# Rework of the statistics waits on VectorE and of the GpSimd operand copies, with new semaphore counts, in the attention and FFN phases

A Trainium2 kernel in raw Bass, reviewed for correctness before it was run.

## The reference

~~~python
import numpy as np
import jax
import jax.numpy as jnp
def _softmax(x, axis=-1):
    return jax.nn.softmax(x, axis=axis)
def _gelu(x):
    return jax.nn.gelu(x, approximate=True)
def _silu(x):
    return jax.nn.silu(x)
def _sigmoid(x):
    return jax.nn.sigmoid(x)
def _layernorm(x, axis=-1, eps=1e-05):
    m = jnp.mean(x, axis=axis, keepdims=True)
    v = jnp.var(x, axis=axis, keepdims=True)
    return (x - m) / jnp.sqrt(v + eps)
def _scatter_add(tgt, idx, src, axis=0):
    return tgt.at[idx].add(src)
def _segment_sum(src, seg, n):
    return jax.ops.segment_sum(src, seg, n)
kernel_name = 'mk_vit_tower_postln_d1_tok_img2048_r4_3fd0f7'
def setup_inputs(seed: int=0):
    np.random.seed(seed)
    _w = jnp.asarray
    def _rec_inputs():
        import jax
        import jax.numpy as jnp
        _rk = jax.random.key(seed)
        x = -0.00178296 + 0.498989 * jax.random.normal(jax.random.fold_in(_rk, 1), (16, 256, 64, 2), jnp.float32)
        return x
    x = _rec_inputs()
    def _L0_tok_setup():
        import jax, jax.numpy as jnp
        import numpy as np
        H, N, CCH, LLEN = (256, 64, 1, 512)
        key = jax.random.key(seed)
        k1, k2 = jax.random.split(key, 2)
        log_dt = jax.random.uniform(k1, (H,), jnp.float32, float(np.log(0.001)), float(np.log(0.1)))
        C = 0.5 * jax.random.normal(k2, (CCH, H, N, 2), jnp.float32)
        log_w_real = jnp.full((H, N), float(np.log(0.5)), jnp.float32)
        w_imag = jnp.broadcast_to(np.pi * jnp.arange(N, dtype=jnp.float32), (H, N)) + jnp.zeros((H, N), jnp.float32)
        return {'C': C, 'log_dt': log_dt, 'log_w_real': log_w_real, 'w_imag': w_imag, 'L': LLEN}
    _L0_tok_all = _L0_tok_setup()
    _L0_tok_in = {k: v for k, v in _L0_tok_all.items() if k in ('log_dt', 'log_w_real', 'w_imag')}
    del _L0_tok_all
    def _L0_attn_setup():
        import jax, jax.numpy as jnp
        import numpy as np
        NUM_HEADS = 16
        LN_EPS = 1e-05
        def _rope(x):
            S, D = (x.shape[-2], x.shape[-1])
            rot = D // 2
            inv_freq = 1.0 / 10000.0 ** (jnp.arange(0, rot, 2, dtype=jnp.float32) / rot)
            ang = jnp.arange(S, dtype=jnp.float32)[:, None] * inv_freq[None, :]
            ang = jnp.repeat(ang, 2, axis=-1)
            cos, sin = (jnp.cos(ang), jnp.sin(ang))
            xr, xp = (x[..., :rot], x[..., rot:])
            x1, x2 = (xr[..., 0::2], xr[..., 1::2])
            rot_half = jnp.stack((-x2, x1), axis=-1).reshape(xr.shape)
            xr = xr * cos + rot_half * sin
            return jnp.concatenate([xr, xp], axis=-1)
        key = jax.random.key(seed)
        k1, k2, k3 = jax.random.split(key, 3)
        B, S, D = (4, 512, 512)
        X = jax.random.normal(k1, (B, S, D), dtype=jnp.float32)
        ln_w = jnp.ones((D,), dtype=jnp.float32)
        ln_b = jnp.zeros((D,), dtype=jnp.float32)
        W_in = jax.random.normal(k2, (D, 3 * D), dtype=jnp.float32) * 0.02
        W_out = jax.random.normal(k3, (D, D), dtype=jnp.float32) * 0.02
        return {'X': X, 'ln_w': ln_w, 'ln_b': ln_b, 'W_in': W_in, 'W_out': W_out}
    _L0_attn_all = _L0_attn_setup()
    _L0_attn_in = {k: v for k, v in _L0_attn_all.items() if k in ('ln_w', 'ln_b', 'W_in', 'W_out')}
    del _L0_attn_all
    def _L0_ffn_setup():
        import jax, jax.numpy as jnp
        import numpy as np
        EPS = 1e-08
        def _rmsnorm(x, g):
            return g * (x * jax.lax.rsqrt(jnp.mean(x * x, axis=-1, keepdims=True) + EPS))
        def _act_quant(x):
            scale = 127.0 / jnp.clip(jnp.max(jnp.abs(x), axis=-1, keepdims=True), 0.0001, None)
            y = jnp.clip(jnp.round(x * scale), -128, 127) / scale
            return x + jax.lax.stop_gradient(y - x)
        def _ternary_quant(w):
            s = jnp.mean(jnp.abs(w))
            wq = jnp.round(jnp.tanh(w / (s + EPS))) * jnp.arctanh(s)
            return w + jax.lax.stop_gradient(wq - w)
        def _linear_bit(x, w, g):
            xq = _act_quant(_rmsnorm(x, g))
            wq = _ternary_quant(w)
            return jnp.einsum('bsd,od->bso', xq, wq)
        key = jax.random.key(seed)
        k = jax.random.split(key, 4)
        B, S, D, H = (4, 512, 512, 2048)
        std_up = float(np.sqrt(2.0 / (D + H)))
        std_dn = float(np.sqrt(2.0 / (H + D)))
        return {'x': jax.random.normal(k[0], (B, S, D), dtype=jnp.float32), 'w1': jax.random.normal(k[1], (H, D), dtype=jnp.float32) * std_up, 'g1': jnp.ones((D,), dtype=jnp.float32), 'w2': jax.random.normal(k[2], (H, D), dtype=jnp.float32) * std_up, 'g2': jnp.ones((D,), dtype=jnp.float32), 'w3': jax.random.normal(k[3], (D, H), dtype=jnp.float32) * std_dn, 'g3': jnp.ones((H,), dtype=jnp.float32)}
    _L0_ffn_all = _L0_ffn_setup()
    _L0_ffn_in = {k: v for k, v in _L0_ffn_all.items() if k in ('w1', 'g1', 'w2', 'g2', 'w3', 'g3')}
    del _L0_ffn_all
    return {'x': x, 'L0_tok_log_dt': _L0_tok_in['log_dt'], 'L0_tok_log_w_real': _L0_tok_in['log_w_real'], 'L0_tok_w_imag': _L0_tok_in['w_imag'], 'L0_attn_ln_w': _L0_attn_in['ln_w'], 'L0_attn_ln_b': _L0_attn_in['ln_b'], 'L0_attn_W_in': _L0_attn_in['W_in'], 'L0_attn_W_out': _L0_attn_in['W_out'], 'L0_ffn_w1': _L0_ffn_in['w1'], 'L0_ffn_g1': _L0_ffn_in['g1'], 'L0_ffn_w2': _L0_ffn_in['w2'], 'L0_ffn_g2': _L0_ffn_in['g2'], 'L0_ffn_w3': _L0_ffn_in['w3'], 'L0_ffn_g3': _L0_ffn_in['g3']}
def reference(x, L0_tok_log_dt, L0_tok_log_w_real, L0_tok_w_imag, L0_attn_ln_w, L0_attn_ln_b, L0_attn_W_in, L0_attn_W_out, L0_ffn_w1, L0_ffn_g1, L0_ffn_w2, L0_ffn_g2, L0_ffn_w3, L0_ffn_g3):
    import jax
    import jax.numpy as jnp
    def _L0_tok_ref(C, log_dt, log_w_real, w_imag, L):
        import jax, jax.numpy as jnp
        import numpy as np
        H, N, CCH, LLEN = (256, 64, 1, 512)
        dt = jnp.exp(log_dt)
        Cc = C[..., 0] + 1j * C[..., 1]
        w = -jnp.exp(log_w_real) + 1j * w_imag
        dtA = w * dt[:, None]
        K = dtA[:, :, None] * jnp.arange(L)
        Cm = Cc * (jnp.exp(dtA) - 1.0) / w
        K = jnp.einsum('chn,hnl->chl', Cm, jnp.exp(K))
        return 2 * K.real
    def _L0_attn_ref(X, ln_w, ln_b, W_in, W_out):
        import jax, jax.numpy as jnp
        import numpy as np
        NUM_HEADS = 16
        LN_EPS = 1e-05
        def _rope(x):
            S, D = (x.shape[-2], x.shape[-1])
            rot = D // 2
            inv_freq = 1.0 / 10000.0 ** (jnp.arange(0, rot, 2, dtype=jnp.float32) / rot)
            ang = jnp.arange(S, dtype=jnp.float32)[:, None] * inv_freq[None, :]
            ang = jnp.repeat(ang, 2, axis=-1)
            cos, sin = (jnp.cos(ang), jnp.sin(ang))
            xr, xp = (x[..., :rot], x[..., rot:])
            x1, x2 = (xr[..., 0::2], xr[..., 1::2])
            rot_half = jnp.stack((-x2, x1), axis=-1).reshape(xr.shape)
            xr = xr * cos + rot_half * sin
            return jnp.concatenate([xr, xp], axis=-1)
        B, S, D = X.shape
        H = NUM_HEADS
        Dh = D // H
        mu = jnp.mean(X, axis=-1, keepdims=True)
        var = jnp.mean(jnp.square(X - mu), axis=-1, keepdims=True)
        Xn = (X - mu) * jax.lax.rsqrt(var + LN_EPS) * ln_w + ln_b
        qkv = jnp.einsum('bsd,df->bsf', Xn, W_in)
        Q, K, V = jnp.split(qkv, 3, axis=-1)
        Q = Q.reshape(B, S, H, Dh).transpose(0, 2, 1, 3)
        K = K.reshape(B, S, H, Dh).transpose(0, 2, 1, 3)
        V = V.reshape(B, S, H, Dh).transpose(0, 2, 1, 3)
        Q, K = (_rope(Q), _rope(K))
        scores = jnp.einsum('bhqd,bhkd->bhqk', Q, K) / jnp.sqrt(jnp.float32(Dh))
        probs = jax.nn.softmax(scores, axis=-1)
        ctx = jnp.einsum('bhqk,bhkd->bhqd', probs, V)
        ctx = ctx.transpose(0, 2, 1, 3).reshape(B, S, D)
        out = jnp.einsum('bsd,df->bsf', ctx, W_out)
        return out + X
    def _L0_ffn_ref(x, w1, g1, w2, g2, w3, g3):
        import jax, jax.numpy as jnp
        import numpy as np
        EPS = 1e-08
        def _rmsnorm(x, g):
            return g * (x * jax.lax.rsqrt(jnp.mean(x * x, axis=-1, keepdims=True) + EPS))
        def _act_quant(x):
            scale = 127.0 / jnp.clip(jnp.max(jnp.abs(x), axis=-1, keepdims=True), 0.0001, None)
            y = jnp.clip(jnp.round(x * scale), -128, 127) / scale
            return x + jax.lax.stop_gradient(y - x)
        def _ternary_quant(w):
            s = jnp.mean(jnp.abs(w))
            wq = jnp.round(jnp.tanh(w / (s + EPS))) * jnp.arctanh(s)
            return w + jax.lax.stop_gradient(wq - w)
        def _linear_bit(x, w, g):
            xq = _act_quant(_rmsnorm(x, g))
            wq = _ternary_quant(w)
            return jnp.einsum('bsd,od->bso', xq, wq)
        swish = jax.nn.silu(_linear_bit(x, w1, g1))
        x_v = _linear_bit(x, w2, g2)
        h = swish * x_v
        return _linear_bit(h, w3, g3)
    h = _L0_tok_ref(x, L0_tok_log_dt, L0_tok_log_w_real, L0_tok_w_imag, 512)
    h = _layernorm(h + _L0_attn_ref(h, L0_attn_ln_w, L0_attn_ln_b, L0_attn_W_in, L0_attn_W_out), axis=-1)
    h = _layernorm(h + _L0_ffn_ref(h, L0_ffn_w1, L0_ffn_g1, L0_ffn_w2, L0_ffn_g2, L0_ffn_w3, L0_ffn_g3), axis=-1)
    return h
_drawn_inputs = setup_inputs
def setup_inputs(seed=0):
    import zlib
    import numpy as np
    out = dict(_drawn_inputs(seed))
    spreads = {'L0_tok_log_w_real': (-0.6931471824645996, 0.2),
     'L0_attn_ln_w': (1.0, 0.2),
     'L0_attn_ln_b': (0.0, 0.1),
     'L0_ffn_g1': (1.0, 0.2),
     'L0_ffn_g2': (1.0, 0.2),
     'L0_ffn_g3': (1.0, 0.2)}
    factors = {}
    for name, (base, spread) in spreads.items():
        noise = np.random.default_rng([zlib.crc32(name.encode()), seed]).standard_normal(out[name].shape)
        drawn = base * np.exp(spread * noise) if base else spread * noise
        out[name] = jnp.asarray(drawn.astype(out[name].dtype))
    for name, factor in factors.items():
        out[name] = (out[name] * factor).astype(out[name].dtype)
    return out
~~~

## The kernel before

This version passed the check below.

Parts that the change does not touch are left out, as marked.

~~~python
from contextlib import ExitStack
import numpy as np
import concourse.bass as bass
from concourse import mybir
F32 = mybir.dt.float32
F16 = mybir.dt.float16
I32 = mybir.dt.int32
ALU = mybir.AluOpType
ACT = mybir.ActivationFunctionType
AX = mybir.AxisListType
P = 128
B, S, D = 16, 256, 512
N = 64
HEADS, DH = 16, 32
HID = 2048
KD = D // P
LB = 8
LA = D // LB
MAGIC = 1.5 * 2.0 ** 23
TWO_PI = 2.0 * np.pi
LN_EPS = 1e-5
def shape_constants():
# ... lines 23 to 40 left out
    cols[:, 4] = 1.0
    rot = DH // 2
    inv_freq = (1.0 / np.float32(10000.0) ** (np.arange(0, rot, 2, dtype=np.float32) / np.float32(rot))).astype(np.float32)
    ang = (np.arange(S, dtype=np.float32)[:, None] * inv_freq[None, :]).astype(np.float32)
    cos = np.cos(ang.astype(np.float64)).reshape(P, 2, rot // 2)
    sin = np.sin(ang.astype(np.float64)).reshape(P, 2, rot // 2)
    rope = np.stack([cos, -sin, sin], 1)
    one_hot = np.zeros((HEADS, HEADS, S))
    one_hot[np.arange(HEADS), np.arange(HEADS)] = 1.0
    return {
        "c_mats": mats.astype(np.float32),
        "c_steps": np.broadcast_to(steps, (P, 3, 8)).astype(np.float32).copy(),
        "c_cols": cols.astype(np.float32),
        "c_rope": rope.astype(np.float32),
# ... lines 55 to 67 left out
def s4d_phase(nc, ps, X, mats, io):
    HC = 8
    STEPS = S // HC
    POOL_T = 1
    with ExitStack() as ctx:
        def sb(name, shape, dt=F32):
            return ctx.enter_context(nc.sbuf_tensor(name, shape, dt))
        def sem(name):
            return ctx.enter_context(nc.semaphore(name))
# ... lines 77 to 83 left out
        O = X[:].rearrange("p c t l -> p (c t l)").rearrange("p (c b g) -> p c b g", c=B, b=LB)
# ... lines 85 to 88 left out
        with ExitStack() as pre:
            def tmp(name, shape, dt=F32):
                return pre.enter_context(nc.sbuf_tensor(name, shape, dt))
# ... lines 92 to 104 left out
            SMALL_ANGLE = 23
            TABLE0 = SMALL_ANGLE + 19
            TABLE_OPS = 4
            with nc.Block() as block:
                @block.sync
                def _(sp):
                    sp.dma_start(mats[:], io["c_mats"]).then_inc(s_load, 16)
                    for hb in range(2):
                        sp.dma_start(wraw[:, 0, hb, :], io["L0_tok_w_imag"][hb * P:(hb + 1) * P, :]).then_inc(s_load, 16)
                        sp.dma_start(wraw[:, 1, hb, :], io["L0_tok_log_w_real"][hb * P:(hb + 1) * P, :]).then_inc(s_load, 16)
                    sp.dma_start(lg[:, 0, :], io["L0_tok_log_dt"].rearrange("(o h) -> o h", o=1).broadcast_to([P, S])).then_inc(s_load, 16)
                    sp.dma_start(steps[:], io["c_steps"]).then_inc(s_load, 16)
                    sp.dma_start(cols[:], io["c_cols"]).then_inc(s_load, 16)
# ... lines 118 to 177 left out
                def _(dve):
                    ch = Chain(dve, s_dve)
                    L = ch.link
# ... lines 181 to 195 left out
                    dt, al = ex[:, 0, :], ex[:, 1, :]
                    th, ang, rho, sin_, half, tanh_, turn, cm1, e1, nr, ni, den, g1, g2 = [x[:] for x in sm]
                    L(tt(th, wi[:], dt, ALU.mult))
                    L(ts(turn, th, 1 / TWO_PI, MAGIC, ALU.mult, ALU.add))
# ... lines 200 to 214 left out
                    dve.wait_ge(s_act, 5)
                    L(stt(out=cm1, in0=half, scalar=-2.0, in1=half, op0=ALU.mult, op1=ALU.mult))
                    L(ts(e1, tanh_, -1.0, 1.0, ALU.mult, ALU.add))
                    L(dve.reciprocal(e1, e1))
# ... lines 219 to 251 left out
        with ExitStack() as mn:
            def tmp(name, shape, dt=F32):
                return mn.enter_context(nc.sbuf_tensor(name, shape, dt))
# ... lines 255 to 261 left out
            with nc.Block() as block:
# ... lines 263 to 299 left out
                def _(pe):
                    def step(i, k, warm):
# ... lines 302 to 306 left out
                        for h in range(HC):
                            half = slice(LA * (h % 2), LA * (h % 2) + LA)
                            out = ps[half, k, (h // 2) * P:(h // 2) * P + P]
                            pe.matmul(out, rr[:, k, h, :], t1[:, k, h].rearrange("p c b -> p (c b)"), start=True, stop=False, skip_group_check=True)
                            ins = pe.matmul(out, rr[:, k, h, :], t2[:, k, h].rearrange("p c b -> p (c b)"), start=False, stop=True, skip_group_check=True)
# ... lines 312 to 346 left out
def attention_weights(nc, ps, io, wi_hi, wi_lo, wo_hi, wo_lo, bias, unq, uno):
    with ExitStack() as ctx:
        def sb(name, shape, dt=F32):
            return ctx.enter_context(nc.sbuf_tensor(name, shape, dt))
        def sem(name):
            return ctx.enter_context(nc.semaphore(name))
# ... lines 353 to 369 left out
        with nc.Block() as block:
# ... lines 371 to 397 left out
            def _(dve):
                ch = Chain(dve, w_chain)
                L = ch.link
# ... lines 401 to 430 left out
                    L(tt(wi_lo[:, k, :], wi[:, k, :], wi_hi[:, k, :], ALU.subtract))
                    dve.wait_ge(w_hi, 2 * k + 2)
                    L(tt(wo_lo[:, k, :], wo[:, k, :], wo_hi[:, k, :], ALU.subtract))
def attention_phase(nc, ps, X, mats, io):
    SCALE = 1.0 / float(np.sqrt(DH))
    ROT = DH // 2
    KM = 96
    with ExitStack() as ctx:
        def sb(name, shape, dt=F32):
            return ctx.enter_context(nc.sbuf_tensor(name, shape, dt))
        def sem(name):
            return ctx.enter_context(nc.semaphore(name))
        wi_hi, wi_lo = sb("wi_hi", [P, KD, 3 * D], F16), sb("wi_lo", [P, KD, 3 * D], F16)
        wo_hi, wo_lo = sb("wo_hi", [P, KD, D], F16), sb("wo_lo", [P, KD, D], F16)
        bias = sb("qkv_bias", [P, 3, D])
        unq, uno = sb("unq", [P, 1]), sb("uno", [P, 1])
        attention_weights(nc, ps, io, wi_hi, wi_lo, wo_hi, wo_lo, bias, unq[:], uno[:])
        rope = sb("rope", [P, 3, 2, ROT // 2])
        ident16 = sb("ident16", [P, P], F16)
        ones = sb("ones", [P, DH])
        half = sb("minus_half", [P, 2])
        xh = sb("xh", [P, 2, D])
        xT_hi, xT_lo = sb("xT_hi", [P, KD, S], F16), sb("xT_lo", [P, KD, S], F16)
        qk = sb("qk", [P, 2, 2, D])
        ro1, ro2 = sb("ro1", [P, 2, 2 * HEADS, ROT // 2, 2]), sb("ro2", [P, 2, 2 * HEADS, ROT // 2, 2])
        V = sb("V", [P, 2, D])
        qs = sb("qs", [P, 2, HEADS, 3, DH], F16)
        ks = sb("ks", [P, 2, HEADS, 3, DH], F16)
        QT, KT = sb("QT", [P, HEADS, S], F16), sb("KT", [P, HEADS, S], F16)
        mneg = sb("mneg", [P, 2, HEADS], F16)
        mrow = sb("mrow", [P, S], F16)
        PT = sb("PT", [P, 4, 2, 2, S])
        rinv = sb("rinv", [P, 2, S])
        cf = sb("cf", [P, 2, S])
        CT_hi, CT_lo = sb("CT_hi", [P, 4, S], F16), sb("CT_lo", [P, 4, S], F16)
        z = sb("z", [P, 2, D])
        st1, mv1, ve1, rs1, rx1 = (sb(n, s) for n, s in (("st1", [P, 2, 6]), ("mv1", [P, 2, 2]), ("ve1", [P, 2]), ("rs1", [P, 2]), ("rx1", [P, 2])))
        st2, mv2, ve2, rs2 = (sb(n, s) for n, s in (("st2", [P, 2, 6]), ("mv2", [P, 2, 2]), ("ve2", [P, 2]), ("rs2", [P, 2])))
        PAIRS = [slice(0, 2), slice(2, 4)]
        RING0, CTX0 = 4, 6
        a_const, a_set = sem("a_const"), sem("a_set")
        ring_full = [sem("ring_full0"), sem("ring_full1")]
        ring_free = [sem("ring_free0"), sem("ring_free1")]
        a_stat, a_pow1, a_rx, a_xh, a_xhi = (sem(n) for n in ("a_stat", "a_pow1", "a_rx", "a_xh", "a_xhi"))
        a_rope, a_hi, a_lo, a_dup = sem("a_rope"), sem("a_hi"), sem("a_lo"), sem("a_dup")
        a_max, a_red, a_mT, a_m1, a_mrow = sem("a_max"), sem("a_red"), sem("a_mT"), sem("a_m1"), sem("a_mrow")
        a_st, a_exp, a_pv, a_inv, a_ctx, a_chi, a_clo = (sem(n) for n in ("a_st", "a_exp", "a_pv", "a_inv", "a_ctx", "a_chi", "a_clo"))
        a_stat2, a_pow2, a_h = sem("a_stat2"), sem("a_pow2"), sem("a_h")
        def uses(cur, nxt, nn):
            order = []
# ... lines 481 to 487 left out
        PER = 18
# ... lines 489 to 502 left out
        def bank16(bank):
            return ps[:, bank, :].bitcast(F16)
        def run(eng, it):
            it(-1, False, True, True, False)
            it(0, True, True, True, False)
            with eng.Fori(1, B - 2) as c:
                it(c, True, True, True, True)
            it(B - 2, True, True, False, True)
            it(B - 1, True, False, False, True)
        with nc.Block() as block:
            @block.sync
            def _(sp):
                sp.dma_start(rope[:], io["c_rope"]).then_inc(a_const, 16)
                sp.dma_start(ident16[:], io["c_ident16"]).then_inc(a_const, 16)
                sp.dma_start(KT[KM:KM + HEADS, :, :], io["c_onehot"]).then_inc(a_const, 16)
            @block.gpsimd
            def _(pool):
                pool.memset(ones[:], 1.0).then_inc(a_set, 1)
                pool.memset(half[:], -0.5).then_inc(a_set, 1)
                pool.wait_ge(a_set, 2)
                pool.wait_ge(a_stat, 5)
                pool.tensor_tensor(rs1[:], ve1[:], half[:], ALU.pow).then_inc(a_pow1, 1)
                def it(c, cur, nxt, nn, prev):
                    if nxt:
                        for t in range(2):
                            pool.wait_ge(a_set, 2)
                            pool.wait_ge(a_hi, 4 * (c + 1) + 2 * t + 1)
                            pool.tensor_copy(qs[:, t, :, 2, :], qs[:, t, :, 0, :]).then_inc(a_dup, 1)
                            pool.wait_ge(a_set, 2)
                            pool.wait_ge(a_hi, 4 * (c + 1) + 2 * t + 2)
                            pool.tensor_copy(ks[:, t, :, 1, :], ks[:, t, :, 0, :]).then_inc(a_dup, 1)
                    if nn:
                        pool.wait_ge(a_stat, 5 * (c + 3))
                        pool.tensor_tensor(rs1[:], ve1[:], half[:], ALU.pow).then_inc(a_pow1, 1)
                    if cur:
                        pool.wait_ge(a_stat2, 5 * (c + 1))
                        pool.tensor_tensor(rs2[:], ve2[:], half[:], ALU.pow).then_inc(a_pow2, 1)
                run(pool, it)
            @block.tensor
            def _(pe):
                pe.wait_ge(a_const, 3 * 16)
                pe.wait_ge(a_set, 2)
                def transpose_x(r, b):
                    for t in range(2):
                        bank, s, n = r.of("X", t)
                        if not (isinstance(n, int) and n == 0):
                            pe.wait_ge(ring_free[s], n)
                        pe.wait_ge(a_xh, 2 * b + t + 1)
                        for k in range(KD):
                            ins = pe.transpose(ps[:, bank, k * P:(k + 1) * P], xh[:, t, k * P:(k + 1) * P], mats[:, 0, :])
                        ins.then_inc(ring_full[s], 1)
                def three(out, lhs, rhs):
                    (ah, al), (bh, bl) = lhs, rhs
                    for k in range(KD):
                        pe.matmul(out, ah(k), bh(k), start=(k == 0), stop=False)
                        pe.matmul(out, ah(k), bl(k), start=False, stop=False)
# ... lines 559 to 568 left out
                def it(c, cur, nxt, nn, prev):
# ... lines 570 to 584 left out
                    if cur:
# ... lines 586 to 589 left out
                        for t in range(2):
                            ins = pe.transpose(mbank[KM:KM + HEADS, t * P:(t + 1) * P], mneg[:, t, :], ident16[:])
                        ins.then_inc(a_mT, 1)
                        pe.wait_ge(a_mrow, c + 1)
                    def context(g):
# ... lines 595 to 602 left out
                        for part in range(2):
                            for kt in range(2):
                                for h in range(4):
                                    hh = 4 * g + h
                                    lhs = V[:, kt, hh * DH:(hh + 1) * DH] if part == 0 else ones[:]
                                    ins = pe.matmul(ps[32 * h:32 * h + 32, bank, part * S:(part + 1) * S], lhs,
                                                    PT[:, (hh // 2) % 4, hh % 2, kt, :], start=(kt == 0), stop=(kt == 1),
                                                    skip_group_check=True)
                        ins.then_inc(a_pv, 1)
                    if cur:
                        for g in range(4):
                            for pr in range(2):
# ... lines 615 to 617 left out
                                for h in range(2):
                                    for kt in range(2):
                                        hh = 2 * y + h
                                        ins = pe.matmul(ps[:, 2 * pr + h, kt * S:(kt + 1) * S], KT[0:KM + HEADS, hh, kt * P:(kt + 1) * P],
                                                        QT[0:KM + HEADS, hh, :], start=True, stop=True)
                                ins.then_inc(a_st, 1)
                            if g:
                                context(g - 1)
                    def stacks(t):
                        pe.wait_ge(a_lo, 4 * (c + 1) + 2 * t + 2)
                        pe.wait_ge(a_dup, 4 * (c + 1) + 2 * t + 2)
                        for i in range(4):
                            bank, s, m = r.of("T", 4 * t + i)
                            pe.wait_ge(ring_free[s], m)
                            src = qs if i < 2 else ks
                            for h in range(8):
                                hh = 8 * (i % 2) + h
# ... lines 635 to 656 left out
            def _(act):
# ... lines 658 to 662 left out
                def it(c, cur, nxt, nn, prev):
                    r = Ring(c, cur, nxt, nn)
                    def high(t):
                        act.wait_ge(a_rope, 8 * (c + 1) + 4 * t + 4)
                        act.copy(qs[:, t, :, 0, :], qk[:, t, 0, :].rearrange("p (h d) -> p h d", h=HEADS)).then_inc(a_hi, 1)
                        act.copy(ks[:, t, :, 0, :], qk[:, t, 1, :].rearrange("p (h d) -> p h d", h=HEADS)).then_inc(a_hi, 1)
                    def exps(g):
                        for pr in range(2):
# ... lines 671 to 694 left out
                    if cur:
                        ctx_high(0)
                        exps(2)
                        ctx_high(1)
                        exps(3)
                    if nxt:
                        stacks_out(0)
                    if cur:
                        ctx_high(2)
                        ctx_high(3)
                    if nxt:
                        stacks_out(1)
                    if nn:
                        x_hi(r, c + 2)
                x_hi(First(), 0)
                run(act, it)
            @block.vector
            def _(dve):
                tt, ts, stt = dve.tensor_tensor, dve.tensor_scalar, dve.scalar_tensor_tensor
                def normalise(b):
                    n = 5 * b
                    if not isinstance(b, int) or b:
                        dve.wait_ge(a_xh, 2 * b)
                    for t in range(2):
                        dve.bn_stats(st1[:, t, :], X[:, b, t, :]).then_inc(a_stat, 1)
                    for t in range(2):
                        dve.wait_ge(a_set, 2)
                        dve.wait_ge(a_stat, n + 1 + t)
                        dve.bn_aggr(mv1[:, t, :], st1[:, t, :]).then_inc(a_stat, 1)
                    dve.wait_ge(a_stat, n + 4)
                    ts(ve1[:], mv1[:, :, 1], LN_EPS, None, ALU.add).then_inc(a_stat, 1)
                def normalised(b):
                    dve.wait_ge(a_pow1, b + 1)
                    ts(rx1[:], rs1[:], 256.0, None, ALU.mult).then_inc(a_rx, 1)
                    dve.wait_ge(a_rx, b + 1)
                    for t in range(2):
                        ts(xh[:, t, :], X[:, b, t, :], mv1[:, t, 0:1], rx1[:, t:t + 1], ALU.subtract, ALU.mult).then_inc(a_xh, 1)
                def x_lo(r, b):
                    for t in range(2):
                        bank, s, n = r.of("X", t)
                        dve.wait_ge(a_xhi, 2 * b + 1 + t)
                        tt(xT_lo[:, :, t * P:(t + 1) * P], ps[:, bank, :].rearrange("p (k q) -> p k q", k=KD),
                           xT_hi[:, :, t * P:(t + 1) * P], ALU.subtract).then_inc(ring_free[s], 1)
                def it(c, cur, nxt, nn, prev):
                    r = Ring(c, cur, nxt, nn)
                    def row_max(j):
                        dve.wait_ge(a_max, 8 * c + j + 1)
                        dve.tensor_reduce(mneg[:, j % 2, 4 * (j // 2):4 * (j // 2) + 4],
                                          ps[:, PAIRS[j % 2], :].rearrange("p b (h k) -> p (b h) k", h=2), AX.X, ALU.max,
                                          negate=True).then_inc(a_red, 1)
# ... lines 745 to 749 left out
                    def rotate(t):
                        n = 8 * (c + 1) + 4 * t
                        for q in range(2):
                            _, s, m = r.of("E", 2 * t + q)
                            dve.wait_ge(ring_free[s], m + 1)
                        rot = qk[:, t].rearrange("p q (h d) -> p (q h) d", d=DH)[:, :, 0:ROT].rearrange("p h (i e) -> p h i e", e=2)
                        o1, o2 = ro1[:, t], ro2[:, t]
                        def table(k):
                            return rope[:, k, t, :].unsqueeze(1).to_broadcast([P, 2 * HEADS, ROT // 2])
                        tt(o1, rot, table(0).unsqueeze(3).to_broadcast([P, 2 * HEADS, ROT // 2, 2]), ALU.mult).then_inc(a_rope, 1)
                        tt(o2[:, :, :, 0], rot[:, :, :, 1], table(1), ALU.mult).then_inc(a_rope, 1)
                        tt(o2[:, :, :, 1], rot[:, :, :, 0], table(2), ALU.mult).then_inc(a_rope, 1)
                        dve.wait_ge(a_rope, n + 3)
                        tt(rot, o1, o2, ALU.add).then_inc(a_rope, 1)
                    def low(t):
                        for q, (dst, part) in enumerate(((qs, 1), (ks, 2))):
                            dve.wait_ge(a_hi, 4 * (c + 1) + 2 * t + q + 1)
                            tt(dst[:, t, :, part, :], qk[:, t, q, :].rearrange("p (h d) -> p h d", h=HEADS), dst[:, t, :, 0, :],
                               ALU.subtract).then_inc(a_lo, 1)
                    def context_out(g):
# ... lines 770 to 784 left out
                    if cur:
                        dve.wait_ge(a_mT, c + 1)
                        dve.tensor_copy(mrow[KM:KM + HEADS, :], bank16(CTX0 + 1)[KM:KM + HEADS, 0:S]).then_inc(a_m1, 1)
                        dve.wait_ge(a_m1, c + 1)
                        dve.tensor_copy(QT[KM:KM + HEADS, :, :], mrow[KM:KM + HEADS, :].unsqueeze(1).to_broadcast([HEADS, HEADS, S])).then_inc(a_mrow, 1)
                    if nxt:
                        rotate(0)
# ... lines 792 to 808 left out
                        context_out(3)
                        context_low(2)
                        context_low(3)
                    if nxt:
                        for t in range(2):
                            bank, s, m = r.of("V", t)
                            dve.wait_ge(ring_full[s], m + 1)
                            stt(out=V[:, t, :], in0=ps[:, bank, :], scalar=2.0 ** -16, in1=bias[:, 2, :], op0=ALU.mult, op1=ALU.add).then_inc(ring_free[s], 1)
                    if nn:
                        x_lo(r, c + 2)
                    if cur:
                        n = 5 * c
                        for t in range(2):
                            bank, s, m = r.of("O", t)
                            dve.wait_ge(ring_full[s], m + 1)
                            stt(out=z[:, t, :], in0=ps[:, bank, :], scalar=uno[:, 0:1], in1=X[:, c, t, :], op0=ALU.mult, op1=ALU.add).then_inc(ring_free[s], 1)
                        for t in range(2):
                            bank, s, m = r.of("O", t)
                            dve.wait_ge(ring_free[s], m + 1)
                            dve.bn_stats(st2[:, t, :], z[:, t, :]).then_inc(a_stat2, 1)
                        for t in range(2):
                            dve.wait_ge(a_set, 2)
                            dve.wait_ge(a_stat2, n + 1 + t)
                            dve.bn_aggr(mv2[:, t, :], st2[:, t, :]).then_inc(a_stat2, 1)
                        dve.wait_ge(a_stat2, n + 4)
                        ts(ve2[:], mv2[:, :, 1], LN_EPS / 4, None, ALU.add).then_inc(a_stat2, 1)
                def second_norm(b):
                    dve.wait_ge(a_pow2, b + 1)
                    for t in range(2):
                        ts(X[:, b, t, :], z[:, t, :], mv2[:, t, 0:1], rs2[:, t:t + 1], ALU.subtract, ALU.mult).then_inc(a_h, 1)
                    dve.wait_ge(a_h, 2 * b + 2)
                normalise(0)
                normalised(0)
                x_lo(First(), 0)
                run(dve, it)
                second_norm(B - 1)
def ffn_weight_phase(nc, ps, mats, io, w1T, w2T, w3T, atanh):
    PIECE, PIECES = 1024, HID * D // P // 1024
    HALVINGS = 3
    with ExitStack() as ctx:
        def sb(name, shape, dt=F32):
            return ctx.enter_context(nc.sbuf_tensor(name, shape, dt))
        def sem(name):
            return ctx.enter_context(nc.semaphore(name))
        raw = sb("w_raw", [P, 2, PIECES * PIECE])
        tern = sb("w_tern", [P, PIECES * PIECE], F16)
        ident16 = sb("w_ident16", [P, P], F16)
        ones = sb("w_ones", [P, P])
        part = sb("w_part", [P, 16])
        rs = sb("w_rs", [P, 3])
# ... lines 859 to 870 left out
        with nc.Block() as block:
# ... lines 872 to 880 left out
            def _(pool):
                pool.memset(ones[:], 1.0).then_inc(g_ones, 1)
            @block.tensor
            def _(pe):
                pe.wait_ge(g_ones, 1)
                pe.wait_ge(g_id, 16)
                for w in range(3):
                    pe.wait_ge(g_sum, w + 1)
                    pe.matmul(ps[:, 0, w:w + 1], ones[:], rs[:, w:w + 1], start=True, stop=True).then_inc(g_tot, 1)
                    for i in range(8):
                        pe.wait_ge(g_tern, PIECES * w + (PIECES if w == 2 else PIECES // 2 * (i // KD + 1)))
# ... lines 892 to 915 left out
            def _(dve):
                ch = Chain(dve, g_chain)
                L = ch.link
# ... lines 919 to 949 left out
                    L(tt(s, s, a[1][:], ALU.mult))
                L(tt(a[3][:], s, s, ALU.mult))
                L(ts(a[4][:], a[3][:], 1.0 / 15, None, ALU.mult))
                for k in (13, 11, 9, 7, 5, 3):
                    L(stt(out=a[4][:], in0=a[4][:], scalar=1.0 / k, in1=a[3][:], op0=ALU.add, op1=ALU.mult))
                L(stt(out=atanh, in0=a[4][:], scalar=1.0, in1=s, op0=ALU.add, op1=ALU.mult))
                L(ts(atanh, atanh, 2.0 ** HALVINGS, None, ALU.mult))
def ffn_phase(nc, ps, X, io, w1T, w2T, w3T, atanh, out):
    ROUND = MAGIC + 0x6600
    OFFSET = 1536.0
    RMS_EPS = 1e-8
    CHUNKS = HID // 512
    with ExitStack() as ctx:
        def sb(name, shape, dt=F32):
            return ctx.enter_context(nc.sbuf_tensor(name, shape, dt))
        def sem(name):
            return ctx.enter_context(nc.semaphore(name))
        g12 = sb("g12", [P, 2, D])
        g3 = sb("g3", [P, HID])
        at127 = sb("at127", [P, 3])
        half = sb("f_halfb", [P, 1])
        off = sb("f_off", [P, 2])
        ident16 = sb("f_ident16", [P, P], F16)
        u = sb("f_u", [P, 2, D])
        q = sb("f_qq", [P, 2, D])
        qT = sb("f_qT", [P, 2, KD, P], F16)
        sqx = sb("f_sqx", [P, D])
        sq = sb("f_sqo", [P, 2, 512])
        gate = sb("f_gate", [P, 2, 512])
        v = sb("f_vv", [P, HID])
        u3 = sb("f_u3b", [P, HID])
        q3 = sb("f_q3b", [P, HID])
        low, low3 = q[:].bitcast(F16).rearrange("p i (d w) -> p i d w", w=2)[:, :, :, 0], q3[:].bitcast(F16).rearrange("p (d w) -> p d w", w=2)[:, :, 0]
        q3T = sb("f_q3Tb", [P, HID // P, P], F16)
        z = sb("f_zb", [P, D])
        amax = sb("f_amaxb", [P, 2])
        ssum, msq, rms = sb("f_ssum", [P, 1]), sb("f_msq", [P, 1]), sb("f_rms", [P, 1])
        top, topr = sb("f_top", [P, 2]), sb("f_topr", [P, 2])
        s12 = sb("f_s12", [P, 2])
        d12 = sb("f_d12", [P, 2, 2])
        ss3, am3 = sb("f_ss3", [P, CHUNKS]), sb("f_am3b", [P, CHUNKS])
        t3 = [sb(f"f_t3{i}", [P, 1]) for i in range(8)]
        rms3 = sb("f_rms3", [P, 1])
        s3 = sb("f_s3b", [P, 1])
        d3 = sb("f_d3b", [P, 2])
        st, mv, ve, rz = sb("f_stb", [P, 6]), sb("f_mv", [P, 2]), sb("f_ve", [P, 1]), sb("f_rz", [P, 1])
        names = ("f_const f_set f_half f_u f_am f_ssq f_pow f_sc f_q f_qT f_qTo f_a f_b f_silu f_v f_sq f_u3 f_am3 f_s3 f_pow3 "
                 "f_q3 f_q3T f_q3oa f_q3ov f_y f_z f_st f_powz f_h f_out").split()
        K = {n: sem(n + "_s") for n in names}
        SC, S3, ST = 5, 10, 3
        def bank16(bank):
            return ps[:, bank, :].bitcast(F16)
        def run(eng, tile):
            tile(0, 0, False, True, True, False)
            tile(0, 1, True, True, True, False)
            with eng.Fori(1, B - 1) as c:
                tile(c, 0, True, True, True, True)
                tile(c, 1, True, True, True, True)
            tile(B - 1, 0, True, False, True, True)
            tile(B - 1, 1, True, False, False, True)
        def before(c, t):
            return (c, 0) if t else (c - 1, 1)
        with nc.Block() as block:
            @block.sync
            def _(sp):
                sp.dma_start(ident16[:], io["c_ident16"]).then_inc(K["f_const"], 16)
                for i, name in enumerate(("L0_ffn_g1", "L0_ffn_g2")):
                    sp.dma_start(g12[:, i, :], io[name].rearrange("(o d) -> o d", o=1).broadcast_to([P, D])).then_inc(K["f_const"], 16)
                sp.dma_start(g3[:], io["L0_ffn_g3"].rearrange("(o d) -> o d", o=1).broadcast_to([P, HID])).then_inc(K["f_const"], 16)
                def store(c):
                    sp.wait_ge(K["f_h"], 2 * (c + 1))
# ... lines 1021 to 1025 left out
            def _(pool):
                pool.memset(half[:], -0.5).then_inc(K["f_half"], 1)
                pool.wait_ge(K["f_half"], 1)
                pool.wait_ge(K["f_const"], 4 * 16)
# ... lines 1030 to 1032 left out
                    for i in range(2):
                        pool.tensor_tensor(u[:, i, :], X[:, c, t, :], g12[:, i, :], ALU.mult).then_inc(K["f_u"], 1)
                def power_front(T):
                    pool.wait_ge(K["f_sc"], SC * T + 1)
                    pool.tensor_tensor(rms[:], msq[:], half[:], ALU.pow).then_inc(K["f_pow"], 1)
                def tile(c, t, back, front, ahead, both):
                    T = 2 * c + t
                    for j in range(CHUNKS):
                        pool.wait_ge(K["f_v"], CHUNKS * T + j + 1)
                        cols = slice(512 * j, 512 * j + 512)
                        pool.tensor_tensor(u3[:, cols], v[:, cols], g3[:, cols], ALU.mult).then_inc(K["f_u3"], 1)
                    if front:
                        gains(c + 1, t, T + 2, False)
                    pool.wait_ge(K["f_s3"], S3 * T + 4)
                    pool.tensor_tensor(rms3[:], t3[2][:], half[:], ALU.pow).then_inc(K["f_pow3"], 1)
                    if front:
                        power_front(T + 2)
                    if back:
                        power_last(T - 1)
                def power_last(T):
                    pool.wait_ge(K["f_st"], ST * T + 3)
                    pool.tensor_tensor(rz[:], ve[:], half[:], ALU.pow).then_inc(K["f_powz"], 1)
                for T in range(2):
                    gains(0, T, T, T == 0)
                    power_front(T)
                run(pool, tile)
                power_last(2 * B - 1)
            @block.tensor
            def _(pe):
                pe.wait_ge(K["f_const"], 4 * 16)
                def inputs(T, first):
                    pe.wait_ge(K["f_q"], 2 * T + 2)
                    if not first:
                        pe.wait_ge(K["f_qTo"], T)
                    for i in range(2):
                        for k in range(KD):
                            ins = pe.transpose(bank16(7)[:, (KD * i + k) * P:(KD * i + k + 1) * P], low[:, i, k * P:(k + 1) * P], ident16[:])
                    ins.then_inc(K["f_qT"], 1)
                def last_product(T, c, t, fill):
                    pe.wait_ge(K["f_q3"], T + 1)
                    for b in range(2):
# ... lines 1074 to 1087 left out
                def tile(c, t, back, front, ahead, both):
                    T = 2 * c + t
# ... lines 1090 to 1110 left out
            def _(act):
                act.wait_ge(K["f_set"], 3)
                def sum_squares(c, t, T):
                    if not (isinstance(T, int) and T == 0):
                        act.wait_ge(K["f_ssq"], T)
                    act.activation(sqx[:], X[:, c, t, :], ACT.Square, accum_out=ssum[:]).then_inc(K["f_ssq"], 1)
                def quantise(T):
                    act.wait_ge(K["f_sc"], SC * T + 4)
                    for i in range(2):
                        act.activation(q[:, i, :], u[:, i, :], ACT.Identity, scale=s12[:, i:i + 1], bias=off[:, 0:1]).then_inc(K["f_q"], 1)
# ... lines 1121 to 1131 left out
                def tile(c, t, back, front, ahead, both):
                    T = 2 * c + t
# ... lines 1134 to 1148 left out
                    if front:
                        sum_squares(c + 1, t, T + 2)
                    act.wait_ge(K["f_s3"], S3 * T + 9)
                    act.activation(q3[:], u3[:], ACT.Identity, scale=s3[:], bias=off[:, 0:1]).then_inc(K["f_q3"], 1)
                    if ahead:
# ... lines 1154 to 1164 left out
            def _(dve):
                tt, ts, stt = dve.tensor_tensor, dve.tensor_scalar, dve.scalar_tensor_tensor
                ts(at127[:], atanh, 1.0 / 127, None, ALU.mult).then_inc(K["f_set"], 1)
                def front_a(c, t, T):
                    dve.wait_ge(K["f_u"], 2 * T + 2)
# ... lines 1170 to 1172 left out
                def front_b(c, t, T):
                    n = SC * T
                    dve.wait_ge(K["f_am"], T + 1)
                    dve.wait_ge(K["f_pow"], T + 1)
                    ts(top[:], amax[:], rms[:], 1e-4, ALU.mult, ALU.max).then_inc(K["f_sc"], 1)
                    dve.wait_ge(K["f_sc"], n + 2)
                    dve.reciprocal(topr[:], top[:]).then_inc(K["f_sc"], 1)
                    dve.wait_ge(K["f_sc"], n + 3)
                    ts(s12[:], topr[:], rms[:], 127.0, ALU.mult, ALU.mult).then_inc(K["f_sc"], 1)
                    tt(d12[:, t, :], top[:], at127[:, 0:2], ALU.mult).then_inc(K["f_sc"], 1)
                def largest(T, j):
                    dve.wait_ge(K["f_u3"], CHUNKS * T + j + 1)
                    dve.tensor_reduce(am3[:, j:j + 1], u3[:, 512 * j:512 * j + 512], AX.X, ALU.max, apply_absolute_value=True).then_inc(K["f_am3"], 1)
                def finish(c, t, T):
                    dve.wait_ge(K["f_powz"], T + 1)
                    ts(X[:, c, t, :], z[:], mv[:, 0:1], rz[:], ALU.subtract, ALU.mult).then_inc(K["f_h"], 1)
                    dve.wait_ge(K["f_h"], T + 1)
                def residual(c, t, T):
                    n = ST * T
                    dve.wait_ge(K["f_y"], T + 1)
                    stt(out=z[:], in0=ps[:, 6, :], scalar=d3[:, t:t + 1], in1=X[:, c, t, :], op0=ALU.mult, op1=ALU.add).then_inc(K["f_z"], 1)
                    dve.wait_ge(K["f_z"], T + 1)
                    dve.bn_stats(st[:], z[:]).then_inc(K["f_st"], 1)
                    dve.wait_ge(K["f_set"], 3)
                    dve.wait_ge(K["f_st"], n + 1)
                    dve.bn_aggr(mv[:], st[:]).then_inc(K["f_st"], 1)
                    dve.wait_ge(K["f_st"], n + 2)
                    ts(ve[:], mv[:, 1:2], LN_EPS, None, ALU.add).then_inc(K["f_st"], 1)
                def q3_out(T):
                    dve.wait_ge(K["f_q3T"], 2 * T + 2)
                    ts(q3T[:, 8:16, :].rearrange("p k q -> p (k q)"), bank16(5)[:, :], -OFFSET, None, ALU.add).then_inc(K["f_q3ov"], 1)
                def tile(c, t, back, front, ahead, both):
                    T = 2 * c + t
                    cb, tb = before(c, t)
                    def value(j):
                        dve.wait_ge(K["f_silu"], CHUNKS * T + j + 1)
                        dve.wait_ge(K["f_b"], CHUNKS * T + j + 1)
                        tt(v[:, 512 * j:512 * j + 512], ps[:, 2 + j % 2, :], gate[:, j % 2, :], ALU.mult).then_inc(K["f_v"], 1)
                    if back:
                        dve.wait_ge(K["f_q3"], T)
                    value(0)
                    if back and not (isinstance(T, int) and T < 2):
                        cc, tc = before(cb, tb)
                        finish(cc, tc, T - 2)
                    value(1)
                    largest(T, 0)
                    value(2)
# ... lines 1220 to 1224 left out
                    largest(T, 3)
                    n = S3 * T
                    x = [a[:] for a in t3]
                    def step(k, ins, wait=True):
# ... lines 1229 to 1249 left out
                    if back:
                        residual(cb, tb, T - 1)
                dve.memset(off[:, 0:1], ROUND).then_inc(K["f_set"], 1)
                dve.memset(off[:, 1:2], -OFFSET).then_inc(K["f_set"], 1)
                dve.wait_ge(K["f_set"], 3)
                for T in range(2):
                    front_a(0, T, T)
# ... lines 1257 to 1262 left out
def program(nc, io, out):
    with ExitStack() as ctx:
        X = ctx.enter_context(nc.sbuf_tensor("X", [P, B, 2, D], F32))
        mats = ctx.enter_context(nc.sbuf_tensor("mats", [P, 5, P], F32))
        ps = ctx.enter_context(nc.psum_tensor("ps", [P, 8, 512], F32))
        s4d_phase(nc, ps, X, mats, io)
        attention_phase(nc, ps, X, mats, io)
        w1T = ctx.enter_context(nc.sbuf_tensor("w1T", [P, KD, HID], F16))
        w2T = ctx.enter_context(nc.sbuf_tensor("w2T", [P, KD, HID], F16))
        w3T = ctx.enter_context(nc.sbuf_tensor("w3T", [P, HID // P, D], F16))
        atanh = ctx.enter_context(nc.sbuf_tensor("atanh", [P, 3], F32))
        ffn_weight_phase(nc, ps, mats, io, w1T, w2T, w3T, atanh[:])
        ffn_phase(nc, ps, X, io, w1T, w2T, w3T, atanh[:], out)
_INS = ["x", "L0_tok_log_dt", "L0_tok_log_w_real", "L0_tok_w_imag", "L0_attn_ln_w", "L0_attn_ln_b", "L0_attn_W_in",
        "L0_attn_W_out", "L0_ffn_w1", "L0_ffn_g1", "L0_ffn_w2", "L0_ffn_g2", "L0_ffn_w3", "L0_ffn_g3"]
def kernel(**inputs):
# ... lines 1279 to 1283 left out
    io = {name: nc.dram_tensor(name, a.shape, mybir.dt.from_np(a.dtype), kind="ExternalInput").ap() for name, a in arrays.items()}
    out = nc.dram_tensor("out", (B, S, D), F32, kind="ExternalOutput").ap()
# ... lines 1286 to 1289 left out
~~~

## The change

The change drops the doubled waits that stood before each `bn_aggr` and before each GpSimd copy of the fp16 high parts. One wait now covers both `bn_stats` results and is taken by a small `memset` of a scratch tile `held`, so the `bn_aggr` instructions follow with no wait of their own. The GpSimd copies become multiplications by a broadcast tile of ones, each behind its one real wait. The counts per batch or tile on `a_stat`, `a_stat2` and `f_st` each rise by one for the extra instruction.

~~~diff
--- before.py
+++ after.py
@@ -447,8 +447,9 @@
         attention_weights(nc, ps, io, wi_hi, wi_lo, wo_hi, wo_lo, bias, unq[:], uno[:])
         rope = sb("rope", [P, 3, 2, ROT // 2])
         ident16 = sb("ident16", [P, P], F16)
         ones = sb("ones", [P, DH])
+        held = sb("held", [P, 1])
         half = sb("minus_half", [P, 2])
         xh = sb("xh", [P, 2, D])
         xT_hi, xT_lo = sb("xT_hi", [P, KD, S], F16), sb("xT_lo", [P, KD, S], F16)
         qk = sb("qk", [P, 2, 2, D])
@@ -519,24 +520,23 @@
             def _(pool):
                 pool.memset(ones[:], 1.0).then_inc(a_set, 1)
                 pool.memset(half[:], -0.5).then_inc(a_set, 1)
                 pool.wait_ge(a_set, 2)
-                pool.wait_ge(a_stat, 5)
+                pool.wait_ge(a_stat, 6)
                 pool.tensor_tensor(rs1[:], ve1[:], half[:], ALU.pow).then_inc(a_pow1, 1)
+                by_one = ones[:].rearrange("p (h d) -> p h d", h=1).broadcast_to([P, HEADS, DH])
                 def it(c, cur, nxt, nn, prev):
                     if nxt:
                         for t in range(2):
-                            pool.wait_ge(a_set, 2)
                             pool.wait_ge(a_hi, 4 * (c + 1) + 2 * t + 1)
-                            pool.tensor_copy(qs[:, t, :, 2, :], qs[:, t, :, 0, :]).then_inc(a_dup, 1)
-                            pool.wait_ge(a_set, 2)
+                            pool.tensor_tensor(qs[:, t, :, 2, :], qs[:, t, :, 0, :], by_one, ALU.mult).then_inc(a_dup, 1)
                             pool.wait_ge(a_hi, 4 * (c + 1) + 2 * t + 2)
-                            pool.tensor_copy(ks[:, t, :, 1, :], ks[:, t, :, 0, :]).then_inc(a_dup, 1)
+                            pool.tensor_tensor(ks[:, t, :, 1, :], ks[:, t, :, 0, :], by_one, ALU.mult).then_inc(a_dup, 1)
                     if nn:
-                        pool.wait_ge(a_stat, 5 * (c + 3))
+                        pool.wait_ge(a_stat, 6 * (c + 3))
                         pool.tensor_tensor(rs1[:], ve1[:], half[:], ALU.pow).then_inc(a_pow1, 1)
                     if cur:
-                        pool.wait_ge(a_stat2, 5 * (c + 1))
+                        pool.wait_ge(a_stat2, 6 * (c + 1))
                         pool.tensor_tensor(rs2[:], ve2[:], half[:], ALU.pow).then_inc(a_pow2, 1)
                 run(pool, it)
             @block.tensor
             def _(pe):
@@ -711,18 +711,18 @@
             @block.vector
             def _(dve):
                 tt, ts, stt = dve.tensor_tensor, dve.tensor_scalar, dve.scalar_tensor_tensor
                 def normalise(b):
-                    n = 5 * b
+                    n = 6 * b
                     if not isinstance(b, int) or b:
                         dve.wait_ge(a_xh, 2 * b)
                     for t in range(2):
                         dve.bn_stats(st1[:, t, :], X[:, b, t, :]).then_inc(a_stat, 1)
+                    dve.wait_ge(a_stat, n + 2)
+                    dve.memset(held[:], 0.0).then_inc(a_stat, 1)
                     for t in range(2):
-                        dve.wait_ge(a_set, 2)
-                        dve.wait_ge(a_stat, n + 1 + t)
                         dve.bn_aggr(mv1[:, t, :], st1[:, t, :]).then_inc(a_stat, 1)
-                    dve.wait_ge(a_stat, n + 4)
+                    dve.wait_ge(a_stat, n + 5)
                     ts(ve1[:], mv1[:, :, 1], LN_EPS, None, ALU.add).then_inc(a_stat, 1)
                 def normalised(b):
                     dve.wait_ge(a_pow1, b + 1)
                     ts(rx1[:], rs1[:], 256.0, None, ALU.mult).then_inc(a_rx, 1)
@@ -825,13 +825,13 @@
                         for t in range(2):
                             bank, s, m = r.of("O", t)
                             dve.wait_ge(ring_free[s], m + 1)
                             dve.bn_stats(st2[:, t, :], z[:, t, :]).then_inc(a_stat2, 1)
+                        dve.wait_ge(a_stat2, n + 2)
+                        dve.memset(held[:], 0.0).then_inc(a_stat2, 1)
                         for t in range(2):
-                            dve.wait_ge(a_set, 2)
-                            dve.wait_ge(a_stat2, n + 1 + t)
                             dve.bn_aggr(mv2[:, t, :], st2[:, t, :]).then_inc(a_stat2, 1)
-                        dve.wait_ge(a_stat2, n + 4)
+                        dve.wait_ge(a_stat2, n + 5)
                         ts(ve2[:], mv2[:, :, 1], LN_EPS / 4, None, ALU.add).then_inc(a_stat2, 1)
                 def second_norm(b):
                     dve.wait_ge(a_pow2, b + 1)
                     for t in range(2):
@@ -966,9 +966,9 @@
             return ctx.enter_context(nc.semaphore(name))
         g12 = sb("g12", [P, 2, D])
         g3 = sb("g3", [P, HID])
         at127 = sb("at127", [P, 3])
-        half = sb("f_halfb", [P, 1])
+        half, held = sb("f_halfb", [P, 1]), sb("f_held", [P, 1])
         off = sb("f_off", [P, 2])
         ident16 = sb("f_ident16", [P, P], F16)
         u = sb("f_u", [P, 2, D])
         q = sb("f_qq", [P, 2, D])
@@ -995,9 +995,9 @@
         st, mv, ve, rz = sb("f_stb", [P, 6]), sb("f_mv", [P, 2]), sb("f_ve", [P, 1]), sb("f_rz", [P, 1])
         names = ("f_const f_set f_half f_u f_am f_ssq f_pow f_sc f_q f_qT f_qTo f_a f_b f_silu f_v f_sq f_u3 f_am3 f_s3 f_pow3 "
                  "f_q3 f_q3T f_q3oa f_q3ov f_y f_z f_st f_powz f_h f_out").split()
         K = {n: sem(n + "_s") for n in names}
-        SC, S3, ST = 5, 10, 3
+        SC, S3, ST = 5, 10, 4
         def bank16(bank):
             return ps[:, bank, :].bitcast(F16)
         def run(eng, tile):
             tile(0, 0, False, True, True, False)
@@ -1049,9 +1049,9 @@
                         power_front(T + 2)
                     if back:
                         power_last(T - 1)
                 def power_last(T):
-                    pool.wait_ge(K["f_st"], ST * T + 3)
+                    pool.wait_ge(K["f_st"], ST * T + 4)
                     pool.tensor_tensor(rz[:], ve[:], half[:], ALU.pow).then_inc(K["f_powz"], 1)
                 for T in range(2):
                     gains(0, T, T, T == 0)
                     power_front(T)
@@ -1192,12 +1192,12 @@
                     dve.wait_ge(K["f_y"], T + 1)
                     stt(out=z[:], in0=ps[:, 6, :], scalar=d3[:, t:t + 1], in1=X[:, c, t, :], op0=ALU.mult, op1=ALU.add).then_inc(K["f_z"], 1)
                     dve.wait_ge(K["f_z"], T + 1)
                     dve.bn_stats(st[:], z[:]).then_inc(K["f_st"], 1)
-                    dve.wait_ge(K["f_set"], 3)
                     dve.wait_ge(K["f_st"], n + 1)
+                    dve.memset(held[:], 0.0).then_inc(K["f_st"], 1)
                     dve.bn_aggr(mv[:], st[:]).then_inc(K["f_st"], 1)
-                    dve.wait_ge(K["f_st"], n + 2)
+                    dve.wait_ge(K["f_st"], n + 3)
                     ts(ve[:], mv[:, 1:2], LN_EPS, None, ALU.add).then_inc(K["f_st"], 1)
                 def q3_out(T):
                     dve.wait_ge(K["f_q3T"], 2 * T + 2)
                     ts(q3T[:, 8:16, :].rearrange("p k q -> p (k q)"), bank16(5)[:, :], -OFFSET, None, ALU.add).then_inc(K["f_q3ov"], 1)
~~~

## The check

The check is the build for the chip, then a run in the instruction-level simulator with its race detector on. The run must end, and the outputs must be finite and agree with the reference within bounds. The ways it can end:

A. it passes
B. a data race: two accesses to the same memory (SBUF, PSUM or DRAM) that nothing orders, a PSUM bank conflict among them
C. a semaphore race: a wait that different increments can meet, or an increment or clear that is not ordered with a wait and can change what the wait sees
D. deadlock or hang: instructions wait on each other for ever, whether the build finds the cycle, the simulator stops, or the run times out
E. NaN or inf turns up in an output or on the way
F. wrong values: finite, but they differ from the reference by more than the check allows
G. a read of memory that was never written or still holds another tile's data, or an access out of bounds
H. the build refuses the kernel: no space, an operand or instruction that the hardware rules do not allow, or a check of the builder such as low-precision accumulation
I. the chip stops the program with an error

## The review, before the run

**Counts on `a_stat` (first norm).** One `normalise(b)` now gives two `bn_stats`, one `memset`, two `bn_aggr` and one `ts`, which is six increments.
- `n = 6 * b`. The wait `n + 2` covers both `bn_stats`, and `n + 5` covers both `bn_aggr`.
- GpSimd waits for 6 at the start and for `6 * (c + 3)` after `normalise(c + 2)`. Both match, from c = -1 (12) up to the last trip. Safe.

**Counts on `f_st` (FFN).** `ST` becomes 4: `bn_stats`, `memset`, `bn_aggr`, `ts`.
- `residual` uses `n = ST * T` with waits `n + 1` and `n + 3`, and `power_last` waits for `ST * T + 4`. Safe.

**Counts on `a_stat2` (second norm).** This is the place that deserves the least trust. The block now also gives six increments per batch, and GpSimd's wait became `6 * (c + 1)`. However, the base in the `if cur:` block of the VectorE `it` is still `n = 5 * c`. That line sits above the `stt(out=z[:, t, :], ...)` loop, and no hunk touches it. The new waits are therefore 5c+2 and 5c+5, where 6c+2 and 6c+5 are needed.

- c = 0: the waits are 2 and 5, which is correct.
- c = 1: the count starts at 6. `dve.wait_ge(a_stat2, n + 2)` asks for 7, which the first `bn_stats` alone supplies. The second `bn_stats`, which brings 8, is not covered, yet `bn_aggr(mv2[:, 1, :], st2[:, 1, :])` reads its output.
- c = 1, later wait: `n + 5` asks for 10. The memset brings 9, the first `bn_aggr` 10 and the second 11. `ts(ve2[:], mv2[:, :, 1], ...)` reads `mv2[:, 1, 1]` before the second is covered.
- c = 2: the wait asks for 12, and 12 was reached at the end of batch 1. Neither `bn_stats` of this batch is covered.
- c = 5 and up: 5c+5 ≤ 6c, so the wait before `ve2` is stale as well.

No other wait lies between these producers and consumers. The `ring_free` waits order `z`, not `st2`. The `memset` on `held` comes after the weak wait and is itself never waited on before the `bn_aggr`.

Program order on VectorE does not stand in for the wait. The Trainium skill's VectorE page says that the drain between two operations does not make a same-engine read after a write safe. The kernel agrees, since it waits on its own semaphores throughout, for example `dve.wait_ge(a_rope, n + 3)` before the add in `rotate`.

The stale waits are too low, not too high, so nothing hangs. GpSimd's `6 * (c + 1)` is exact, so `rs2` and `second_norm` stay ordered. If the simulator executes each engine in order, the values may even come out right. The fault would then show as an unordered write and read of `st2` in the first trip of the loop.

**A semaphore race instead?** Every `a_stat2` increment comes from VectorE, in order. The passing version already waited for `n + 1` with both `bn_stats` issued, so that pattern is accepted.

**GpSimd copies.** `by_one` views `ones` as [P, 1, 32] broadcast to [P, 16, 32], the shape of `qs[:, t, :, 2, :]`.
- `ones` is covered by the initial `pool.wait_ge(a_set, 2)`.
- An fp16 value times 1.0 is exact.
- Mixed fp16 and fp32 inputs already occur on VectorE in `x_lo`; on GpSimd this is a small risk.
- `a_dup` still gets four increments per batch.

**`held`.** It is only written, only by VectorE, and up to c = 0 each write is followed by a correct wait. Its four bytes per partition fit: the attention phase uses about 190 KiB of roughly 208.

**Dropped `a_set` / `f_set` waits on VectorE.** VectorE reads neither `ones` nor `minus_half`, and `f_set` is waited on before the first tile. Safe.

Chances: A 7%, B 83%, C 3%, D 1%, E 1%, F 2%, G 1%, H 2%, I 0%.

Forecast: B

## The result

The version failed with a data race.

~~~text
RaceCondition: Single-core race (core 0)
READ(st2) without proper synchronization with prior op WRITE(st2) which is DVE instruction #357, but this READ is only synchronized with DVE instructions through #356.
Prior Instruction I-3281 : DVE BNStats wait:S[ring_free1]>=R[DVE_tmp_3260] out=[dt.float32@st2_set+6:[[12, 128], [1, 6]]] in=[dt.float32@z_set+512:[[1024, 128], [1, 512]]]  update:S[a_stat2]++1
Current Instruction I-3289 : DVE BNStatsAggregate out=[dt.float32@mv2_set+2:[[4, 128], [1, 2]]] in=[dt.float32@st2_set+6:[[12, 128], [1, 6]]]  update:S[a_stat2]++1
~~~

## The repair

A later version passed the same check. Against the failing version:

~~~diff
--- before.py
+++ after.py
@@ -811,19 +811,19 @@
                         context_low(3)
                     if nxt:
                         for t in range(2):
                             bank, s, m = r.of("V", t)
                             dve.wait_ge(ring_full[s], m + 1)
                             stt(out=V[:, t, :], in0=ps[:, bank, :], scalar=2.0 ** -16, in1=bias[:, 2, :], op0=ALU.mult, op1=ALU.add).then_inc(ring_free[s], 1)
                     if nn:
                         x_lo(r, c + 2)
                     if cur:
-                        n = 5 * c
+                        n = 6 * c
                         for t in range(2):
                             bank, s, m = r.of("O", t)
                             dve.wait_ge(ring_full[s], m + 1)
                             stt(out=z[:, t, :], in0=ps[:, bank, :], scalar=uno[:, 0:1], in1=X[:, c, t, :], op0=ALU.mult, op1=ALU.add).then_inc(ring_free[s], 1)
                         for t in range(2):
                             bank, s, m = r.of("O", t)
                             dve.wait_ge(ring_free[s], m + 1)
                             dve.bn_stats(st2[:, t, :], z[:, t, :]).then_inc(a_stat2, 1)
                         dve.wait_ge(a_stat2, n + 2)
~~~

## Why

**The fault.** The second norm in the attention phase now makes six increments of `a_stat2` per batch: two `bn_stats`, one `memset` of `held`, two `bn_aggr` and one `ts`. The waits in that block are counted from `n`, and the line that sets it was left at the old stride of five: `n = 5 * c`. The two sibling blocks were moved to their new strides: `n = 6 * b` in `normalise`, and `ST` to 4 for the FFN. GpSimd's wait for the same semaphore also became `6 * (c + 1)`.

**The arithmetic.**
- c = 0 ends with `a_stat2` at 6. Its waits, 2 and 5, are right.
- c = 1 is the first trip of `eng.Fori(1, B - 2)`. `bn_stats` for t = 0 brings the count to 7 and `bn_stats` for t = 1 brings it to 8.
- `dve.wait_ge(a_stat2, n + 2)` asks for 5 + 2 = 7, which the first `bn_stats` alone supplies.
- `memset` and the two `bn_aggr` follow with no other wait. The first `bn_aggr` reads `st2[:, 0, :]`, which 7 covers. The second reads `st2[:, 1, :]`, which it does not.

**The message.** The prior instruction writes `st2_set+6` from `z_set+512`, so it is `bn_stats` for t = 1. The current one reads `st2_set+6` into `mv2_set+2`, so it is `bn_aggr` for t = 1. The tool says the read is ordered only through #356, while the write is #357. In the code the VectorE operation just before `bn_stats` for t = 1 is `bn_stats` for t = 0. A wait that covers the first and not the second is what 5c + 2 gives at c = 1. At c = 2 the wait would be 12, already reached when batch 1 ended, so `st2[:, 0, :]` would be uncovered too. The report of t = 1 alone therefore fits c = 1. The trip is inferred, since the tool prints none.

**What else the same line broke.** `dve.wait_ge(a_stat2, n + 5)` asks for 10 at c = 1, where the count runs 9 (`memset`), 10 and 11 (`bn_aggr`). The `ts` into `ve2` reads `mv2[:, :, 1]` with the second `bn_aggr` uncovered. The tool stopped before this read, so no report of it is shown.

**The repair.** Its only changed line is `n = 6 * c`. The waits become 6c + 2 and 6c + 5. At c = 1 these are 8 and 11, after both `bn_stats` and after both `bn_aggr`. At c = 15 they are 92 and 95 of a final 96. Each wait now rests on all its producers, so the repair cures the fault and does not merely silence the checker.

The GpSimd multiplications by `by_one`, the `a_stat` and `f_st` counts, the `held` tiles and the dropped `a_set` and `f_set` waits are left unchanged by the repair, which passed. They are not at fault.

**Not settled.** The evidence does not show what values the failing version would have produced, since the run stopped at the race.

## On a chip

Probably harmful, but not shown by a run. The Trainium skill's VectorE page measured stale same-engine reads between back-to-back VectorE operations and found that one intervening operation removes them. The reported pair has `memset` and the other `bn_aggr` between, which may spare it, whereas from c = 1 on the `ts` into `ve2` directly follows the second `bn_aggr`, whose output it reads, with no wait that covers it, so a stale variance could reach `rs2` and the normalised rows.

## The review in hindsight

The review found the fault and the letter. The deciding step was to compare the six increments of the second norm with the unchanged `n = 5 * c`, and then to work out c = 1: the wait asks for 7, "which the first `bn_stats` alone supplies". That predicted the very pair the tool named, `bn_stats` and `bn_aggr` on `st2[:, 1, :]`.

One omission lies in the use of the VectorE page. The review said that the drain does not make a same-engine read after a write safe, but left out that one intervening VectorE operation removed the staleness in the measurements. For the `st2` pair two operations intervene, so that argument says less about the chip than the review implied. The checker asked for the semaphore although two operations intervened, so the forecast was not affected.

## What to carry to other kernels

When an edit adds or removes an increment in a repeated block, list every expression that carries the old count per trip: the base in the producer, the waits in other engines and any named constant. A base of the form stride times trip, as here, is right at trip 0 even when its stride was left behind, so work out trip 1 and a later one with numbers. A stride that is too small makes waits too low, so they are met too early rather than never, and the race detector can report an access they no longer cover. Program order on VectorE does not replace the wait for that check, and on the chip a back-to-back read without it can be stale.
